# A change to a kernel

A Trainium2 kernel in raw Bass. Each change is traced through the code before it is run; then its result is given, and at the end why.

## The inputs

The reference program's inputs, by name, type and shape:

~~~text
x: float32 [128, 64, 128]
adj: int32 [128, 64, 64]
L0_gnn_W: float32 [128, 128]
L0_gnn_a: float32 [256, 1]
L0_ffn_Wg: float32 [8, 128]
L0_ffn_bg: float32 [8]
L0_ffn_W1: float32 [8, 512, 128]
L0_ffn_b1: float32 [8, 512]
L0_ffn_W2: float32 [8, 128, 512]
L0_ffn_b2: float32 [8, 128]
L1_gnn_weight: float32 [3, 128, 128]
L1_gnn_w_ih: float32 [384, 128]
L1_gnn_w_hh: float32 [384, 128]
L1_gnn_b_ih: float32 [384]
L1_gnn_b_hh: float32 [384]
L1_ffn_gate_w: float32 [128, 16]
L1_ffn_gate_b: float32 [16]
L1_ffn_w1: float32 [16, 128, 256]
L1_ffn_w2: float32 [16, 128, 256]
L1_ffn_w3: float32 [16, 256, 128]
~~~

## The kernel

This version passes the check below. Parts that the changes do not touch are left out, as marked.

~~~python
import concourse.bass as bass
from concourse import mybir
from contextlib import ExitStack
F32 = mybir.dt.float32
BF16 = mybir.dt.bfloat16
I32 = mybir.dt.int32
U32 = mybir.dt.uint32
ALU = mybir.AluOpType
ACT = mybir.ActivationFunctionType
AX = mybir.AxisListType
P = 128
GRAPHS, N, D = 128, 64, 128
TOKENS = GRAPHS * N
NT = TOKENS // P
G = 4
NG = NT // G
# ... lines 17 to 25 stand in the diff
TOPK = 2
LAYERS = 3
REGION = TOKENS + P
ROW = D + 1
class Steps:
    def __init__(self, sem, names):
        self.sem, self.names = sem, names.split()
    def upto(self, name, s):
        return s * len(self.names) + (self.names.index(name) + 1)
def wait(eng, steps, name, s):
    if type(s) is int and s < 0:
        return
    eng.wait_ge(steps.sem, steps.upto(name, s))
def alone(eng, c):
    eng.nop(nofuse=True)
def behind(at, n):
    return type(at.s) is not int or at.s >= n
class At:
    def __init__(self, i, j):
        self.i, self.j = i, j
        self.s = 2 * i + j if type(i) is int else (i * 2 + j if j >= 0 else i * 2 - (-j))
        self.b = j % 2
        k = j // 2
        self.half = i + k if type(i) is int or k >= 0 else i - (-k)
    def back(self, n):
        return self.s - n
# ... lines 52 to 58 left out
def program(nc, x, adj, gat_w, gat_wT, gat_a2, gate0_w, gate0_b, w1, b1, w2, b2,
            gnn_wT, w_ihT, w_hhT, b_ih, b_hh, gate1_w, gate1_b, w12, w3, out):
    with ExitStack() as ctx:
        def sb(name, shape, dt=F32):
            return ctx.enter_context(nc.sbuf_tensor(name, shape, dt))
        c = Shared()
        c.queue0 = nc.dram_tensor("queue0", (E0 * (REGION + P), ROW), F32, kind="Internal").ap()
# ... lines 66 to 69 left out
        c.ident = sb("ident", [P, P])
        c.before = sb("before", [P, P], BF16)
        c.ones = sb("ones", [P, P], BF16)
        c.iota_e = sb("iota_e", [P, E1 + 1])
        c.region = sb("region", [P, E1 + 1])
        c.carry = sb("carry", [P, E1])
        c.ids = sb("ids", [P, TOPK, NT], I32)
        c.prob = sb("prob", [P, TOPK, NT])
        c.half_neg = sb("half_neg", [P, G])
        c.pad = sb("pad", [P, 2 * E1, ROW])
# ... lines 80 to 84 left out
        c.gnn_w = sb("gnn_w", [D, LAYERS * D])
        c.w_ih = sb("w_ih_sb", [D, 3 * D])
        c.w_hh = sb("w_hh_sb", [D, 3 * D])
        c.w_agg = sb("w_agg", [D, LAYERS, 3 * D])
        c.b_ih = sb("b_ih_sb", [D, 3])
        c.b_hh = sb("b_hh_sb", [D, 3])
        c.gate1_w = sb("gate1_w_sb", [D, E1])
        c.gate1_b = sb("gate1_b_sb", [P, E1])
        c.filled = ctx.enter_context(nc.semaphore("filled"))
        c.half_made = ctx.enter_context(nc.semaphore("half_made"))
        c.constants_made = ctx.enter_context(nc.semaphore("constants_made"))
        with ExitStack() as stage:
            up = stage.enter_context(nc.sbuf_tensor("w1_sb", [D, E0 * H0], F32))
            down = stage.enter_context(nc.sbuf_tensor("w2_sb", [P, E0 * H0], F32))
            up_b = stage.enter_context(nc.sbuf_tensor("b1_sb", [P, E0 * H0 // P], F32))
            down_b = stage.enter_context(nc.sbuf_tensor("b2_sb", [P, E0 * D], F32))
            weights, small_weights = ((up, w1), (down, w2)), (
                (up_b[:], b1), (down_b[:], b2.partition_broadcast(P)), (c.gnn_w[:], gnn_wT), (c.w_ih[:], w_ihT),
# ... lines 103 to 106 left out
        with ExitStack() as stage:
            up = stage.enter_context(nc.sbuf_tensor("w12_sb", [D, E1 * 2 * H1], F32))
            down = stage.enter_context(nc.sbuf_tensor("w3_sb", [P, E1 * H1], F32))
# ... lines 110 to 112 left out
class Shared:
    pass
def make_constants(pool, c):
    pool.memset(c.half_neg[:], -0.5).then_inc(c.half_made, 1)
    pool.memset(c.ident[:], 0.0).then_inc(c.filled, 1)
    pool.memset(c.before[:], 1.0).then_inc(c.filled, 1)
# ... lines 119 to 127 left out
              allow_small_or_imprecise_dtypes=True)
    for k in range(TOPK):
        pool.iota(c.ids[:, k, :], pattern=[[TOPK * P, NT]], base=k, channel_multiplier=TOPK)
    pool.wait_ge(c.filled, 2)
    pool.affine_select(out=c.ident[:], in_=c.ident[:], compare_op=ALU.not_equal, fill=1.0,
                       base=0, pattern=[[-1, P]], channel_multiplier=1)
    pool.affine_select(out=c.before[:], in_=c.before[:], compare_op=ALU.is_gt, fill=0.0,
                       base=0, pattern=[[1, P]], channel_multiplier=-1).then_inc(c.constants_made, 1)
    pool.memset(c.pad[:, :, 0:D], 0.0)
    pool.iota(c.pad[:, :, D:ROW].bitcast(I32), pattern=[[P, 2 * E1], [1, 1]],
              base=TOPK * TOKENS, channel_multiplier=1)
def bc(ap, n):
    return ap.unsqueeze(len(ap.shape)).to_broadcast([*ap.shape, n])
def norm_buffers(sb, name):
    m = Shared()
    m.stats = sb(name + "_stats", [P, G, 6])
    m.mv = sb(name + "_mv", [P, G, 2])
    m.vare = sb(name + "_vare", [P, G])
    m.minus_mean = sb(name + "_minus_mean", [P, G])
    m.rstd = sb(name + "_rstd", [P, G])
    m.shift = sb(name + "_shift", [P, G])
# ... lines 149 to 153 left out
def statistics_1(v, c, m, V, at):
    alone(v, c)
    for t in range(G):
        last = v.bn_stats(m.stats[:, t, :], c.x[:, at.s * G + t, :])
    last.then_inc(V.sem, 1)
def statistics_2(v, c, m, V, at):
    wait(v, V, "stats", at.s)
    alone(v, c)
    for t in range(G):
        last = v.bn_aggr(m.mv[:, t, :], m.stats[:, t, :])
    last.then_inc(V.sem, 1)
def statistics_3(v, c, m, V, Gs, at):
    wait(v, V, "agg", at.s)
    wait(v, Gs, "shift", at.back(1))
    v.tensor_scalar(m.minus_mean[:], m.mv[:, :, 0], -1.0, None, ALU.mult)
    v.tensor_scalar(m.vare[:], m.mv[:, :, 1], EPS, None, ALU.add).then_inc(V.sem, 1)
def rstd_and_shift(pool, c, m, V, Gs, A, at):
    wait(pool, V, "vare", at.s)
    wait(pool, A, "normed", at.back(1))
    pool.tensor_tensor(m.rstd[:], m.vare[:], c.half_neg[:], ALU.pow).then_inc(Gs.sem, 1)
    wait(pool, Gs, "rstd", at.s)
    pool.tensor_tensor(m.shift[:], m.minus_mean[:], m.rstd[:], ALU.mult).then_inc(Gs.sem, 1)
def normalise(act, c, m, Gs, A, dst, at):
    wait(act, Gs, "shift", at.s)
    for t in range(G):
        last = act.activation(dst[:, t, 0:D], c.x[:, at.s * G + t, :], ACT.Identity,
                              bias=m.shift[:, t:t + 1], scale=m.rstd[:, t:t + 1])
    last.then_inc(A.sem, 1)
# ... lines 182 to 185 left out
def route_scores(v, r, V, Q, at, experts_n, gate_b):
    s = at.s
    wait(v, Q, "scored", s)
    v.tensor_tensor(r.score[:, :, 0:experts_n], r.ps_score[:, 0:G * experts_n].rearrange("p (t e) -> p t e", t=G),
                    gate_b[:, None, :].to_broadcast([P, G, experts_n]), ALU.add).then_inc(V.sem, 1)
# ... lines 191 to 195 left out
        last = v.max(r.top[b][:, t, :], r.score[:, t, 0:experts_n])
# ... lines 197 to 200 left out
        last = v.max_index(r.where[:, t, :], r.top[b][:, t, :], r.score[:, t, 0:experts_n])
# ... lines 202 to 218 left out
    carry = c.carry[:, 0:experts_n]
# ... lines 220 to 237 left out
def route_vector_3(v, c, r, V, A, at):
# ... lines 239 to 244 left out
    v.tensor_tensor(c.prob[:, 1, bass.ds(s * G, G)], r.egap[:], c.prob[:, 0, bass.ds(s * G, G)],
                    ALU.mult).then_inc(V.sem, 1)
def route_tensor(pe, c, r, V, VR, Q, at, experts_n):
    wait(pe, V, "both", at.s)
    wait(pe, VR, "carried", at.back(1))
# ... lines 250 to 255 left out
def route_buffers(sb, pb, sem, prefix, experts_n):
    r = Shared()
    r.score = sb(prefix + "score", [P, G, experts_n])
    r.top = [sb(prefix + f"top{b}", [P, G, 8]) for b in range(2)]
    r.where = sb(prefix + "where", [P, G, 8], U32)
    r.wheref = sb(prefix + "wheref", [P, G, TOPK])
    r.hot = [[sb(prefix + f"hot{k}_{b}", [P, G, experts_n]) for b in range(2)] for k in range(TOPK)]
    r.both = [sb(prefix + f"both{b}", [P, G, experts_n], BF16) for b in range(2)]
    r.rank = sb(prefix + "rank", [P, G, experts_n])
    r.pick = [sb(prefix + f"pick{k}", [P, G, experts_n]) for k in range(TOPK)]
    r.slotf = sb(prefix + "slotf", [P, TOPK, G])
    r.slots = [sb(prefix + f"slots{b}", [P, TOPK, G], U32) for b in range(2)]
    r.gap = sb(prefix + "gap", [P, G])
    r.egap = sb(prefix + "egap", [P, G])
    r.den = sb(prefix + "den", [P, G])
    r.rows = [[sb(prefix + f"rows{k}_{b}", [P, G, ROW]) for b in range(2)] for k in range(TOPK)]
    r.picked = sem(prefix + "picked")
    r.queued = [sem(prefix + f"queued{b}") for b in range(2)]
    return r
def queue_rows(pool, c, r, V, A, queue, at, first=0, last=TOPK * G):
    wait(pool, V, "slots", at.s)
    wait(pool, A, "rows_copied", at.s)
    alone(pool, c)
    for k, t in [divmod(m, G) for m in range(first, last)]:
# ... lines 280 to 298 stand in the diff
    b.held_i = sb("t_held_i", [P, experts_n], I32)
    b.count_i = sb("t_count_i", [P, experts_n], I32)
    b.count = sb("t_count", [P, experts_n])
    b.unit = sb("t_unit", [P, experts_n])
    b.upto = sb("t_upto", [P, experts_n + 1])
    b.base = sb("t_base", [P, experts_n + 1])
# ... lines 305 to 313 left out
    b.step = sem("t_step")
# ... lines 315 to 317 left out
def tile_table(v, c, b, experts_n):
    count_of = [0]
    def link(instruction):
        count_of[0] += 1
        instruction.then_inc(b.step, 1)
        v.wait_ge(b.step, count_of[0])
    def each(ap, n):
        return ap[:, None, :].to_broadcast([P, PACK, n])
    v.tensor_copy(c.carry_i[0:1, 0:experts_n], c.carry[0:1, 0:experts_n]).then_inc(b.carry_made, 1)
# ... lines 327 to 349 left out
def write_table(eng, c, b, experts_n):
    words = words_of(experts_n)
    eng.wait_ge(b.made, 1)
    eng.dma_start(c.tile_row[0:1, 0:words * PACK].rearrange("o (w q) -> o w q", q=PACK),
                  b.row_i[0:words, :]).then_inc(b.written, 16)
    eng.dma_start(c.tile_words[0:1, LEAD:LEAD + words].rearrange("o (w q) -> o w q", q=1),
                  b.word_i[0:words, :]).then_inc(b.written, 16)
def pad_queues(eng, c, b, queue, experts_n, half):
    per = experts_n // 2
    first = experts_n * REGION + half * per * P
    eng.dma_start(queue[first:first + per * P, :].rearrange("(u p) r -> p u r", p=P),
                  c.pad[:, experts_n + half * per:experts_n + (half + 1) * per, :]).then_inc(b.padded[half], 16)
    eng.wait_ge(b.carry_made, 1)
    for e in range(half, experts_n, 2):
        at = eng.value_load(c.carry_i[0:1, e:e + 1], min_val=e * REGION, max_val=e * REGION + TOKENS)
        eng.dma_start(queue[bass.ds(at, P), :], c.pad[:, e, :]).then_inc(b.padded[half], 16)
def wait_table(sp, b, experts_n):
    for half in range(2):
        sp.wait_ge(b.padded[half], 16 * (experts_n // 2 + 1))
    sp.wait_ge(b.written, 16 * 2)
def load_share(sp, weights, s, loaded):
# ... lines 371 to 376 stand in the diff
            return ctx.enter_context(nc.sbuf_tensor("a_" + name, shape, dt))
        def pb(name, shape, dt=F32):
# ... lines 379 to 641 stand in the diff
                    for t in range(G):
                        last = pe.transpose(ps_p[:, t * P:(t + 1) * P], pbd[:, t, :], c.ident[:])
# ... lines 644 to 683 stand in the diff
    pairs, layers = NG // 2, LAYERS
    with ExitStack() as ctx:
        def sb(name, shape, dt=F32):
            return ctx.enter_context(nc.sbuf_tensor("g_" + name, shape, dt))
        def pb(name, shape, dt=F32):
            return ctx.enter_context(nc.psum_tensor("g_" + name, shape, dt))
        def sem(name):
            return ctx.enter_context(nc.semaphore("g_" + name))
# ... lines 692 to 694 left out
        adj_sb = [sb(f"adj{b}", [P, G, N], I32) for b in two]
        edges = [sb(f"edges{b}", [P, G, P]) for b in two]
        head_norm, tail_norm = norm_buffers(sb, "head"), norm_buffers(sb, "tail")
        xn = sb("xn", [P, G, D])
        state = [[sb(f"state{l}_{b}", [D, GN]) for b in two] for l in range(layers + 1)]
        tok = [sb(f"tok{b}", [P, G, D]) for b in two]
        agg = [sb(f"agg{b}", [D, GN]) for b in two]
# ... lines 702 to 705 left out
        rT = sb("rT", [P, GN])
        r = route_buffers(sb, pb, sem, "q_", E1)
        table = table_buffers(sb, sem, E1)
        ps_r, ps_z = pb("ps_r", [P, GN]), pb("ps_z", [P, GN])
# ... lines 710 to 712 left out
        ps_q = pb("ps_q", [P, GN])
        ps_rows = [ps_q, ps_m]
        r.ps_score = ps_q[:, 0:G * E1]
        r.ps_rank = ps_q[:, G * E1:G * E1 + (G + 1) * E1]
        bias_made = sem("bias_made")
        next_loaded = sem("next_weights_loaded")
        arrived = [sem(f"arrived{b}") for b in two]
        s_turned, s_agged, s_gates = sem("turned"), sem("agged"), sem("gates")
        s_tok, s_aggT, s_r, s_z, s_new = sem("tok"), sem("aggT"), sem("r"), sem("z"), sem("new")
        VR = Steps(sem("v_run"), "reset cand diff scaled state")
# ... lines 723 to 725 left out
        QH, AH, GH = Steps(sem("q_head"), "turned"), Steps(sem("a_head"), "state"), Steps(sem("g_head"), "rstd shift")
        AN = Steps(sem("a_head_norm"), "normed")
        VT = Steps(sem("v_tail"), "x3 stats agg vare ids")
        VS = Steps(sem("v_scores"), "scores top where wheref hot0 hot1 both")
        VK = Steps(sem("v_ranks"), "ranked carried slot0 slot1 slots gap")
        QT1, QT2, QT3, QT4 = (Steps(sem(f"q_tail{k}"), n) for k, n in enumerate(("back", "turned", "scored", "ranked")))
# ... lines 732 to 745 left out
        def after(eng, s, u, back=0):
# ... lines 747 to 749 left out
        def after_step(eng, steps, name, u, back=0):
# ... lines 751 to 1077 left out
    def __init__(self, i, k):
        self.i, self.k = i + k // UNROLL if k >= 0 or type(i) is int else i - (-(k // UNROLL)), k % UNROLL
        self.s = self.i * UNROLL + self.k
    def done(self, back=0):
# ... lines 1082 to 1089 left out
        def sb(name, shape, dt=F32):
            return ctx.enter_context(nc.sbuf_tensor(f"e{layer}_" + name, shape, dt))
        def pb(name, shape, dt=F32):
            return ctx.enter_context(nc.psum_tensor(f"e{layer}_" + name, shape, dt))
        def sem(name):
            return ctx.enter_context(nc.semaphore(f"e{layer}_" + name))
# ... lines 1096 to 1100 left out
        ids = [sb(f"ids{k}", [P, PAIR, 1]) for k in range(UNROLL)]
        y = [sb(f"y{k}", [P, PAIR, D]) for k in range(UNROLL)]
        ps_x = [pb(f"ps_x{b}", [P, 512]) for b in range(2)]
        ps_h = [pb(f"ps_h{b}", [P, PAIR, wide]) for b in range(2)]
        ps_y = [pb(f"ps_y{b}", [P, 512]) for b in range(2)]
        arrived = [sem(f"arrived{k}") for k in range(held_pairs)]
# ... lines 1107 to 1110 left out
        def steps(eng, body, first_word=0, words=0):
# ... lines 1112 to 1136 left out
            def load(p, rows):
                if not p.first(held_pairs):
                    sp.wait_ge(ids_copied, p.done(held_pairs))
                    alone(sp, c)
                for t in range(PAIR):
                    sp.dma_start(xq[p.k % held_pairs][:, t, :], queue[bass.ds(rows[t], P), :]
                                 ).then_inc(arrived[p.k % held_pairs], 16)
# ... lines 1144 to 1292 left out
        def sem(name):
            return ctx.enter_context(nc.semaphore("o_" + name))
        y = [ctx.enter_context(nc.sbuf_tensor(f"o_y{b}", [P, G, TOPK, D], F32)) for b in range(buffers)]
        arrived = [sem(f"arrived{b}") for b in range(buffers)]
# ... lines 1297 to 1300 left out
            def load(s, b):
                sp.dma_start(y[b][:], results_of(c.result1, s)).then_inc(arrived[b], 16)
# ... lines 1303 to 1377 left out
~~~

## The check

Each version is built for the chip and then run in the instruction-level simulator with its race detector on. The run must end, and the outputs must be finite and agree with the reference within bounds. A version can fail by a data race, a semaphore race, a deadlock, NaN or inf, wrong values, a read of memory that it has not written, or a refusal by the build. The simulator fills memory that was never written with NaN and refuses most reads of bytes that still belong to an earlier tile. The race detector takes semaphore waits and drains, with what follows from them, as order. Queue order serves between TensorE's matmuls and transposes, except in the row-tile case below; on another engine it does not order a compute instruction's write after an earlier compute instruction's read, whatever the distance. It also counts as data races, when nothing orders them, two engines on one PSUM bank and 32-partition quadrant, reads included; two matmuls from different row tiles of one tiling mode into one bank and quadrant; and two Pool instructions in which different Q7 cores both read or both write the same 16 partitions, the cores being counted from each operand's start partition. A wait on an engine's compute instruction covers its earlier compute instructions. Most reads of SBUF or PSUM bytes last written under another tensor's name are refused, padding included.

## Change 1, to the kernel above

~~~diff
--- before.py
+++ after.py
@@ -17,9 +17,10 @@
 GN = G * P
 PAIR = 2
 UNROLL = 8
+TURN = 4
 PACK, BITS = 4, 4
 LEAD = 2
-NEG = -9.0e15
+NEG = -float(1 << 55)
 EPS = 1e-5
 E0, H0 = 8, 512
 E1, H1 = 16, 256
@@ -280,19 +281,6 @@
         pool.indirect_dma_start(
             out=queue, out_offset=bass.IndirectOffsetOnAxis(ap=r.slots[at.b][:, k, t:t + 1], axis=0),
             in_=r.rows[k][at.b][:, t, :], in_offset=None).then_inc(r.queued[at.b], 16)
-def five_deep(eng, body):
-    def step(i, j):
-        groups = [At(i, j - lag) for lag in range(5)]
-        if type(i) is int:
-            groups = [g if 0 <= g.s < NG else None for g in groups]
-        body(*groups)
-    for n in range(6):
-        step(n // 2, n % 2)
-    with eng.Fori(3, NG // 2) as i:
-        step(i, 0)
-        step(i, 1)
-    for n in range(4):
-        step(NG // 2, n)
 def table_buffers(sb, sem, experts_n):
     b = Shared()
     b.held = sb("t_held", [P, experts_n])
@@ -371,6 +359,27 @@
     for dst, src in weights:
         share = dst.shape[1] // NG
         sp.dma_start(dst[:, bass.ds(s * share, share)], src[:, bass.ds(s * share, share)]).then_inc(loaded, 16)
+class Group:
+    def __init__(self, i, j):
+        k = j // TURN
+        self.turn = i + k if type(i) is int or k >= 0 else i - (-k)
+        self.b = j % TURN
+        self.s = self.turn * TURN + self.b
+    def back(self, n):
+        return self.s - n
+def staged(eng, body):
+    def step(i, j):
+        groups = [Group(i, j - lag) for lag in range(5)]
+        if type(i) is int:
+            groups = [g if 0 <= g.s < NG else None for g in groups]
+        body(*groups)
+    for j in range(TURN):
+        step(0, j)
+    with eng.Fori(1, NG // TURN) as i:
+        for j in range(TURN):
+            step(i, j)
+    for j in range(4):
+        step(NG // TURN, j)
 def gat_and_routing(nc, c, x, adj, gat_w, gat_wT, gat_a2, gate_w, gate_b, weights, small_weights):
     with ExitStack() as ctx:
         def sb(name, shape, dt=F32):
@@ -379,263 +388,341 @@
             return ctx.enter_context(nc.psum_tensor("a_" + name, shape, dt))
         def sem(name):
             return ctx.enter_context(nc.semaphore("a_" + name))
-        w_sb = sb("w", [D, D + 1])
+        def norm(name):
+            m = Shared()
+            m.stats, m.mv = sb(name + "_stats", [P, G, 6]), sb(name + "_mv", [P, G, 2])
+            m.log, m.rstd, m.shift = (sb(name + n, [P, G]) for n in ("_log", "_rstd", "_shift"))
+            return m
+        w_sb = sb("w", [D, D])
         wT_sb = sb("wT", [D, D])
         a2_sb = sb("a2", [D, 2])
-        wa2_wide = sb("wa2_wide", [D, N])
+        wa_wide = [sb(f"wa{k}_wide", [D, N]) for k in range(2)]
+        ident_b = sb("ident_b", [P, P], BF16)
         gw_sb = sb("gw", [D, E0])
         gb_sb = sb("gb", [P, E0])
-        adj_sb = [sb(f"adj{b}", [P, G, N], I32) for b in range(2)]
-        neg = sb("neg", [P, G, N])
-        norm1, norm2 = norm_buffers(sb, "norm1"), norm_buffers(sb, "norm2")
-        xn, xn2 = sb("xn", [P, G, D]), sb("xn2", [P, G, D])
+        adj_sb = [sb(f"adj{b}", [P, G, N], I32) for b in range(TURN)]
+        neg = [sb(f"neg{b}", [P, G, N], BF16) for b in range(2)]
+        norm1, norm2 = norm("norm1"), norm("norm2")
+        xn = sb("xn", [P, G, D])
         xnT = sb("xnT", [P, GN])
         h = [sb(f"h{b}", [P, G, D + 1]) for b in range(2)]
         e = sb("e", [P, G, N])
         rowmax = sb("rowmax", [P, G])
         pbd = sb("pbd", [P, G, P])
-        rowsum = sb("rowsum", [P, G])
         rinv = sb("rinv", [P, G])
         pT = sb("pT", [P, GN])
         z = sb("z", [P, G, D])
-        zmin = sb("zmin", [P, G, D])
-        zexp = sb("zexp", [P, G, D])
-        act_warm = sb("act_warm", [P, 1])
+        elu = sb("elu", [P, G, D])
         xz = sb("xz", [P, G, D])
+        act_warm, eps = sb("act_warm", [P, 1]), sb("eps", [P, 1])
         rT = sb("rT", [P, GN])
-        r = route_buffers(sb, pb, sem, "r_", E0)
+        score = sb("score", [P, G, E0])
+        top = sb("top", [P, G, 8])
+        where = sb("where", [P, G, 8], U32)
+        hot = sb("hot", [P, TOPK, G, E0])
+        both = sb("both", [P, G + 1, E0], BF16)
+        rank = sb("rank", [P, G, E0])
+        pick = sb("pick", [P, TOPK, G, E0])
+        slots = [sb(f"slots{b}", [P, TOPK, G], U32) for b in range(TURN)]
+        rows = [sb(f"rows{b}", [P, TOPK, G, ROW]) for b in range(TURN)]
+        gap, den = sb("gap", [P, NT]), sb("den", [P, NT])
         table = table_buffers(sb, sem, E0)
         ps_t = pb("ps_t", [P, GN])
-        ps_h = pb("ps_h", [P, 2, GN])
-        ps_s = pb("ps_s", [P, G * N])
+        ps_h = pb("ps_h", [P, GN])
+        ps_s = pb("ps_s", [P, 512])
         ps_p = pb("ps_p", [P, GN])
-        ps_o = pb("ps_o", [P, GN])
+        ps_o = pb("ps_o", [P, 2, GN])
         ps_r = pb("ps_r", [P, GN])
-        ps_q = pb("ps_q", [P, GN])
-        r.ps_score = ps_q[:, 0:G * E0]
-        r.ps_rank = ps_q[:, G * E0:G * E0 + (G + 1) * E0]
+        ps_q = pb("ps_q", [P, 512])
+        scores_ps = ps_q[:, 0:G * E0]
+        ranks_ps = ps_q[:, G * E0:G * E0 + (G + 1) * E0]
+        half_o = ps_o[:, :, 0:2 * (D + 1)].rearrange("p b (j d) -> p b j d", j=2)
+        def halves(ap):
+            return ap.rearrange("p (b j) d -> p b j d", b=2)
         loaded, next_loaded = sem("weights_loaded"), sem("next_weights_loaded")
         small_loaded, product_made = sem("small_weights_loaded"), sem("product_made")
-        arrived = [sem(f"arrived{b}") for b in range(2)]
-        ready = sem("weights_ready")
-        VN1, VN2 = (Steps(sem(f"v_norm{k}"), "stats agg vare") for k in (1, 2))
-        GN1, GN2 = (Steps(sem(f"g_norm{k}"), "rstd shift") for k in (1, 2))
-        AN1, AN2 = (Steps(sem(f"a_norm{k}"), "normed") for k in (1, 2))
+        arrived = [sem(f"arrived{b}") for b in range(TURN)]
+        queued = [sem(f"queued{b}") for b in range(TURN)]
+        wa_made, wa_copied, fixed = sem("wa_made"), sem("wa_copied"), sem("fixed")
+        gap_exp, prob_step = sem("gap_exp"), sem("prob_step")
+        VN1, VN2 = (Steps(sem(f"v_norm{k}"), "stats agg shift") for k in (1, 2))
         VM = Steps(sem("v_mask"), "neg")
-        VA = Steps(sem("v_attend"), "e lrelu masked max centred sum rinv")
-        VU = Steps(sem("v_update"), "z zmin xz x1")
-        VS = Steps(sem("v_scores"), "ids scores top where wheref hot0 hot1 both")
-        VK = Steps(sem("v_ranks"), "ranked carried slot0 slot1 slots gap")
-        VP = Steps(sem("v_weights"), "den p0 p1")
-        AX1, AH1 = Steps(sem("a_turned"), "xnT"), Steps(sem("a_h"), "h")
-        AA, AZ = Steps(sem("a_attend"), "exp pT"), Steps(sem("a_update"), "zexp")
-        AR1, AR2 = Steps(sem("a_rows"), "rT rows_copied"), Steps(sem("a_weights"), "gap_exp")
-        QX, QA = Steps(sem("q_project"), "turned h s"), Steps(sem("q_attend"), "probs_turned mixed")
-        QR1, QR2 = Steps(sem("q_route"), "turned scored"), Steps(sem("q_ranks"), "ranked")
+        VA = Steps(sem("v_attend"), "lrelu max centred")
+        VU = Steps(sem("v_update"), "rinv z xz x1")
+        VS = Steps(sem("v_scores"), "scores ids top where hot both")
+        VK = Steps(sem("v_ranks"), "ranked carried pick slots")
+        AN1, AN2 = (Steps(sem(f"a_norm{k}"), "log rstd normed") for k in (1, 2))
+        AT, AH, AE = Steps(sem("a_turned"), "xnT"), Steps(sem("a_h"), "h"), Steps(sem("a_scores"), "e")
+        AA, AZ = Steps(sem("a_attend"), "exp pT"), Steps(sem("a_elu"), "elu")
+        AR, AC = Steps(sem("a_route"), "rT"), Steps(sem("a_rows"), "rows")
+        QX, QA = Steps(sem("q_project"), "turned h s"), Steps(sem("q_attend"), "turned mixed")
+        QR, QK = Steps(sem("q_route"), "turned scored"), Steps(sem("q_ranks"), "ranked")
         block = ctx.enter_context(nc.Block())
         @block.sync
         def _(sp):
-            def load(at, first):
+            def load(g, first):
                 if not first:
-                    sp.wait_ge(arrived[at.b], 32 * at.half)
+                    sp.wait_ge(arrived[g.b], 32 * g.turn)
                     alone(sp, c)
-                    wait(sp, VM, "neg", at.back(2))
+                    wait(sp, VM, "neg", g.back(TURN))
                     alone(sp, c)
-                rows = x[bass.ds(at.s * GN, GN), :]
-                sp.dma_start(c.x[:, bass.ds(at.s * G, G), :],
-                             rows.rearrange("(t p) d -> p t d", p=P)).then_inc(arrived[at.b], 16)
-                sp.dma_start(adj_sb[at.b][:], adj[bass.ds(at.s * GN, GN), :]
-                             .rearrange("(t p) d -> p t d", p=P)).then_inc(arrived[at.b], 16)
-                if behind(at, 2):
-                    load_share(sp, weights, at.back(2), next_loaded)
-            load(At(0, 0), True)
-            for dst, src in ((w_sb[:, 0:D], gat_w), (wT_sb[:], gat_wT), (a2_sb[:], gat_a2), (gw_sb[:], gate_w),
+                sp.dma_start(c.x[:, bass.ds(g.s * G, G), :],
+                             x[bass.ds(g.s * GN, GN), :].rearrange("(t p) d -> p t d", p=P)).then_inc(arrived[g.b], 16)
+                sp.dma_start(adj_sb[g.b][:], adj[bass.ds(g.s * GN, GN), :]
+                             .rearrange("(t p) d -> p t d", p=P)).then_inc(arrived[g.b], 16)
+                if not first:
+                    load_share(sp, weights, g.back(TURN), next_loaded)
+            load(Group(0, 0), True)
+            for dst, src in ((wT_sb[:], gat_wT), (a2_sb[:], gat_a2), (w_sb[:], gat_w), (gw_sb[:], gate_w),
                              (gb_sb[:], gate_b.partition_broadcast(P))):
                 sp.dma_start(dst, src).then_inc(loaded, 16)
-            load(At(0, 1), True)
+            for j in range(1, TURN):
+                load(Group(0, j), True)
             for dst, src in small_weights:
                 sp.dma_start(dst, src).then_inc(small_loaded, 16)
-            with sp.Fori(1, NG // 2) as i:
-                load(At(i, 0), False)
-                load(At(i, 1), False)
-            for s in (NG - 2, NG - 1):
+            with sp.Fori(1, NG // TURN) as i:
+                for j in range(TURN):
+                    load(Group(i, j), False)
+            for s in range(NG - TURN, NG):
                 load_share(sp, weights, s, next_loaded)
-            sp.wait_ge(loaded, 16 * 5)
             sp.wait_ge(next_loaded, 16 * NG * len(weights))
             pad_queues(sp, c, table, c.queue0, E0, 0)
             wait_table(sp, table, E0)
-            for b in range(2):
-                sp.wait_ge(r.queued[b], 16 * TOPK * G * (NG // 2))
+            for b in range(TURN):
+                sp.wait_ge(queued[b], 16 * TOPK * G * (NG // TURN))
         @block.gpsimd
         def _(pool):
             make_constants(pool, c)
             def body(g0, g1, g2, g3, g4):
                 if g4:
-                    queue_rows(pool, c, r, VK, AR1, c.queue0, g4, 0, 3)
-                if g0:
-                    rstd_and_shift(pool, c, norm1, VN1, GN1, AN1, g0)
-                if g4:
-                    queue_rows(pool, c, r, VK, AR1, c.queue0, g4, 3, 5)
-                if g2:
-                    rstd_and_shift(pool, c, norm2, VN2, GN2, AN2, g2)
-                if g4:
-                    queue_rows(pool, c, r, VK, AR1, c.queue0, g4, 5, 8)
-            five_deep(pool, body)
+                    wait(pool, VK, "slots", g4.s)
+                    wait(pool, AC, "rows", g4.s)
+                    alone(pool, c)
+                    for k in range(TOPK):
+                        for t in range(G):
+                            pool.indirect_dma_start(
+                                out=c.queue0,
+                                out_offset=bass.IndirectOffsetOnAxis(ap=slots[g4.b][:, k, t:t + 1], axis=0),
+                                in_=rows[g4.b][:, k, t, :], in_offset=None).then_inc(queued[g4.b], 16)
+            staged(pool, body)
         @block.vector
         def _(v):
+            v.memset(eps[:], EPS)
+            for b in range(2):
+                v.memset(h[b][:, :, D:D + 1], 1.0)
+            v.memset(both[:], 0.0)
+            v.memset(pbd[:], 0.0).then_inc(fixed, 1)
             v.wait_ge(c.constants_made, 1)
-            v.tensor_copy(c.carry[:], c.region[:, 0:E1])
-            v.memset(pbd[:], 0.0)
-            def finish_weights():
-                v.wait_ge(ready, 1)
-                v.tensor_copy(w_sb[:, D:D + 1], ps_t[:, 0:1])
-                v.tensor_copy(wa2_wide[:], ps_t[:, 1:2].to_broadcast([D, N])).then_inc(ready, 1)
+            v.tensor_copy(ident_b[:], c.ident[:])
+            v.tensor_copy(c.carry[:], c.region[:, 0:E1]).then_inc(fixed, 1)
+            def copy_products():
+                v.wait_ge(wa_made, 1)
+                for k in range(2):
+                    last = v.tensor_copy(wa_wide[k][:], ps_t[:, k:k + 1].to_broadcast([D, N]))
+                last.then_inc(wa_copied, 1)
+            def stats(m, V, s):
+                for t in range(G):
+                    last = v.bn_stats(m.stats[:, t, :], c.x[:, s * G + t, :])
+                last.then_inc(V.sem, 1)
+            def aggregate(m, V, s):
+                wait(v, V, "stats", s)
+                alone(v, c)
+                for t in range(G):
+                    last = v.bn_aggr(m.mv[:, t, :], m.stats[:, t, :])
+                last.then_inc(V.sem, 1)
+            def shift(m, V, A, s):
+                wait(v, A, "rstd", s)
+                v.scalar_tensor_tensor(out=m.shift[:], in0=m.mv[:, :, 0], scalar=-1.0, in1=m.rstd[:],
+                                       op0=ALU.mult, op1=ALU.mult).then_inc(V.sem, 1)
             def body(g0, g1, g2, g3, g4):
                 if g2:
-                    xs = c.x[:, bass.ds(g2.s * G, G), :]
                     wait(v, QA, "mixed", g2.s)
-                    wait(v, VA, "rinv", g2.s)
-                    v.tensor_tensor(z[:], ps_o[:].rearrange("p (t d) -> p t d", t=G), bc(rinv[:], D),
+                    v.reciprocal(halves(rinv[:].unsqueeze(2)), half_o[:, :, :, D:D + 1]).then_inc(VU.sem, 1)
+                if g0:
+                    v.wait_ge(arrived[g0.b], 32 * g0.turn + 32)
+                    alone(v, c)
+                    stats(norm1, VN1, g0.s)
+                if g2:
+                    wait(v, VU, "rinv", g2.s)
+                    wait(v, AZ, "elu", g2.back(1))
+                    v.tensor_tensor(halves(z[:]), half_o[:, :, :, 0:D], halves(bc(rinv[:], D)),
                                     ALU.mult).then_inc(VU.sem, 1)
-                if g0:
-                    v.wait_ge(arrived[g0.b], 32 * g0.half + 32)
-                    statistics_1(v, c, norm1, VN1, g0)
-                if g2:
-                    wait(v, VU, "z", g2.s)
-                    v.tensor_scalar(zmin[:], z[:], 0.0, None, ALU.min).then_inc(VU.sem, 1)
-                if g0:
-                    statistics_2(v, c, norm1, VN1, g0)
-                if g2:
-                    v.scalar_tensor_tensor(out=xz[:], in0=z[:], scalar=0.0, in1=xs,
-                                           op0=ALU.max, op1=ALU.add).then_inc(VU.sem, 1)
-                if g0:
-                    statistics_3(v, c, norm1, VN1, GN1, g0)
-                    if type(g0.s) is int and g0.s == 0:
-                        finish_weights()
-                if g2:
-                    wait(v, VU, "xz", g2.s)
-                    wait(v, AZ, "zexp", g2.s)
-                    v.scalar_tensor_tensor(out=xs, in0=zexp[:], scalar=-1.0, in1=xz[:],
-                                           op0=ALU.add, op1=ALU.add).then_inc(VU.sem, 1)
                 if g1:
-                    wait(v, AH1, "h", g1.s)
-                    wait(v, QX, "s", g1.s)
-                    wait(v, AA, "exp", g1.back(1))
-                    v.tensor_tensor(e[:], ps_s[:].rearrange("p (t n) -> p t n", t=G), bc(h[g1.b][:, :, D], N),
-                                    ALU.add).then_inc(VA.sem, 1)
-                if g2:
-                    wait(v, VU, "x1", g2.s)
-                    statistics_1(v, c, norm2, VN2, g2)
-                if g1:
-                    wait(v, VA, "e", g1.s)
+                    wait(v, AE, "e", g1.s)
                     v.scalar_tensor_tensor(out=e[:], in0=e[:], scalar=0.2, in1=e[:], op0=ALU.mult,
                                            op1=ALU.max).then_inc(VA.sem, 1)
-                if g2:
-                    statistics_2(v, c, norm2, VN2, g2)
+                if g0:
+                    aggregate(norm1, VN1, g0.s)
                 if g1:
                     wait(v, VA, "lrelu", g1.s)
-                    wait(v, VM, "neg", g1.s)
-                    v.tensor_tensor(e[:], e[:], neg[:], ALU.add).then_inc(VA.sem, 1)
-                if g2:
-                    statistics_3(v, c, norm2, VN2, GN2, g2)
-                if g1:
-                    wait(v, VA, "masked", g1.s)
                     v.tensor_reduce(rowmax[:], e[:], AX.X, ALU.max).then_inc(VA.sem, 1)
                 if g0:
-                    v.tensor_scalar(neg[:], adj_sb[g0.b][:], 0.0, NEG, ALU.is_le, ALU.mult).then_inc(VM.sem, 1)
+                    if type(g0.s) is int and g0.s == 0:
+                        copy_products()
+                    if type(g0.s) is not int or g0.s >= 2:
+                        wait(v, QX, "s", g0.back(2))
+                    v.tensor_scalar(neg[g0.b % 2][:], adj_sb[g0.b][:], 0.0, NEG, ALU.is_le, ALU.mult).then_inc(VM.sem, 1)
                 if g1:
                     wait(v, VA, "max", g1.s)
                     v.tensor_tensor(e[:], e[:], bc(rowmax[:], N), ALU.subtract).then_inc(VA.sem, 1)
+                if g0:
+                    shift(norm1, VN1, AN1, g0.s)
                 if g3:
-                    if behind(g3, 2):
-                        v.wait_ge(r.queued[g3.b], 16 * TOPK * G * g3.half)
-                    for k in range(TOPK):
-                        last = v.tensor_copy(r.rows[k][g3.b][:, :, D:ROW].bitcast(I32),
-                                             c.ids[:, k, bass.ds(g3.s * G, G)].unsqueeze(2))
+                    wait(v, QR, "scored", g3.s)
+                    v.tensor_tensor(score[:], scores_ps.rearrange("p (t e) -> p t e", t=G),
+                                    gb_sb[:, None, :].to_broadcast([P, G, E0]), ALU.add).then_inc(VS.sem, 1)
+                    v.tensor_copy(rows[g3.b][:, :, :, D:ROW].bitcast(I32),
+                                  c.ids[:, :, bass.ds(g3.s * G, G)].unsqueeze(3)).then_inc(VS.sem, 1)
+                if g2:
+                    wait(v, VU, "z", g2.s)
+                    xs = c.x[:, bass.ds(g2.s * G, G), :]
+                    v.scalar_tensor_tensor(out=xz[:], in0=z[:], scalar=-1.0, in1=xs,
+                                           op0=ALU.max, op1=ALU.add).then_inc(VU.sem, 1)
+                if g3:
+                    wait(v, VS, "scores", g3.s)
+                    alone(v, c)
+                    for t in range(G):
+                        last = v.max(top[:, t, :], score[:, t, :])
                     last.then_inc(VS.sem, 1)
-                    route_scores(v, r, VS, QR1, g3, E0, gb_sb[:])
-                    route_best(v, c, r, VS, g3, E0)
-                    route_hot(v, c, r, VS, QR2, g3, E0)
-                if g1:
-                    wait(v, AA, "exp", g1.s)
-                    v.tensor_reduce(rowsum[:], pbd[:], AX.X, ALU.add).then_inc(VA.sem, 1)
-                    wait(v, VA, "sum", g1.s)
-                    v.reciprocal(rinv[:], rowsum[:]).then_inc(VA.sem, 1)
-                if g4:
-                    route_vector_3(v, c, r, VP, AR2, g4)
+                if g2:
+                    wait(v, VU, "xz", g2.s)
+                    wait(v, AZ, "elu", g2.s)
+                    v.scalar_tensor_tensor(out=xs, in0=elu[:], scalar=1.0, in1=xz[:],
+                                           op0=ALU.min, op1=ALU.add).then_inc(VU.sem, 1)
                 if g3:
-                    route_ranks(v, c, r, VK, QR2, g3, E0)
-                    route_slots(v, r, VK, None, g3)
-            five_deep(v, body)
+                    wait(v, VS, "top", g3.s)
+                    alone(v, c)
+                    for t in range(G):
+                        last = v.max_index(where[:, t, :], top[:, t, :], score[:, t, :])
+                    last.then_inc(VS.sem, 1)
+                if g2:
+                    wait(v, VU, "x1", g2.s)
+                    alone(v, c)
+                    stats(norm2, VN2, g2.s)
+                if g3:
+                    wait(v, VS, "where", g3.s)
+                    v.tensor_tensor(hot[:], c.iota_e[:, None, None, 0:E0].to_broadcast([P, TOPK, G, E0]),
+                                    bc(where[:, :, 0:TOPK].rearrange("p t k -> p k t"), E0),
+                                    ALU.is_equal).then_inc(VS.sem, 1)
+                if g2:
+                    aggregate(norm2, VN2, g2.s)
+                if g3:
+                    v.tensor_tensor(gap[:, bass.ds(g3.s * G, G)], top[:, :, 1], top[:, :, 0], ALU.subtract)
+                    wait(v, VS, "hot", g3.s)
+                    v.tensor_tensor(both[:, 0:G, :], hot[:, 0, :, :], hot[:, 1, :, :], ALU.add).then_inc(VS.sem, 1)
+                if g2:
+                    shift(norm2, VN2, AN2, g2.s)
+                if g3:
+                    carry = c.carry[:, 0:E0]
+                    wait(v, QK, "ranked", g3.s)
+                    wait(v, VK, "carried", g3.back(1))
+                    v.tensor_tensor(rank[:], ranks_ps[:, 0:G * E0].rearrange("p (t e) -> p t e", t=G),
+                                    carry[:, None, :].to_broadcast([P, G, E0]), ALU.add).then_inc(VK.sem, 1)
+                    wait(v, VK, "ranked", g3.s)
+                    v.tensor_tensor(carry, ranks_ps[:, G * E0:(G + 1) * E0], carry, ALU.add).then_inc(VK.sem, 1)
+                    v.tensor_tensor(pick[:], hot[:], rank[:, None, :, :].to_broadcast([P, TOPK, G, E0]),
+                                    ALU.mult).then_inc(VK.sem, 1)
+                    wait(v, VK, "pick", g3.s)
+                    with nc.allow_low_precision(reason="one term of each sum is not zero, a whole number"):
+                        v.tensor_reduce(slots[g3.b][:], pick[:], AX.X, ALU.add).then_inc(VK.sem, 1)
+            staged(v, body)
             tile_table(v, c, table, E0)
+            v.wait_ge(gap_exp, 1)
+            v.tensor_scalar(den[:], gap[:], 1.0, None, ALU.add).then_inc(prob_step, 1)
+            v.wait_ge(prob_step, 1)
+            v.reciprocal(c.prob[:, 0, :], den[:]).then_inc(prob_step, 1)
+            v.wait_ge(prob_step, 2)
+            v.tensor_tensor(c.prob[:, 1, :], gap[:], c.prob[:, 0, :], ALU.mult)
         @block.scalar
         def _(act):
             act.wait_ge(c.half_made, 1)
+            act.preload_act_table_set("natural_log_exp_and_others")
             act.activation(act_warm[:], c.half_neg[:, 0:1], ACT.Exp)
-            act.wait_ge(ready, 2)
+            act.wait_ge(fixed, 1)
+            def inverse_std(m, V, A, s):
+                wait(act, V, "agg", s)
+                act.activation(m.log[:], m.mv[:, :, 1], ACT.Ln, bias=eps[:]).then_inc(A.sem, 1)
+                wait(act, A, "log", s)
+                act.activation(m.rstd[:], m.log[:], ACT.Exp, scale=-0.5).then_inc(A.sem, 1)
+            def normalise_to(dst, m, s):
+                for t in range(G):
+                    last = act.activation(dst[:, t, 0:D], c.x[:, s * G + t, :], ACT.Identity,
+                                          bias=m.shift[:, t:t + 1], scale=m.rstd[:, t:t + 1])
+                return last
             def body(g0, g1, g2, g3, g4):
                 if g2:
-                    wait(act, VU, "zmin", g2.s)
-                    act.activation(zexp[:], zmin[:], ACT.Exp).then_inc(AZ.sem, 1)
+                    wait(act, VU, "z", g2.s)
+                    wait(act, VU, "x1", g2.back(1))
+                    act.activation(elu[:], z[:], ACT.Exp, bias=1.0).then_inc(AZ.sem, 1)
+                if g0:
+                    inverse_std(norm1, VN1, AN1, g0.s)
                 if g3:
-                    wait(act, QR1, "turned", g3.s)
-                    act.activation(rT[:], ps_r[:], ACT.Copy).then_inc(AR1.sem, 1)
-                    if behind(g3, 2):
-                        act.wait_ge(r.queued[g3.b], 16 * TOPK * G * g3.half)
-                    wait(act, AN2, "normed", g3.s)
-                    for k in range(TOPK):
-                        last = act.activation(r.rows[k][g3.b][:, :, 0:D], xn2[:], ACT.Copy)
-                    last.then_inc(AR1.sem, 1)
+                    wait(act, QR, "turned", g3.s)
+                    act.activation(rT[:], ps_r[:], ACT.Copy).then_inc(AR.sem, 1)
                 if g1:
                     wait(act, VA, "centred", g1.s)
+                    wait(act, QA, "turned", g1.back(1))
+                    alone(act, c)
                     for q in range(2):
-                        rows = slice(q * N, (q + 1) * N)
-                        last = act.activation(pbd[rows, :, q * N:(q + 1) * N], e[rows, :, :], ACT.Exp)
+                        cells = slice(q * N, (q + 1) * N)
+                        last = act.activation(pbd[cells, :, q * N:(q + 1) * N], e[cells, :, :], ACT.Exp)
                     last.then_inc(AA.sem, 1)
                 if g0:
+                    wait(act, VN1, "shift", g0.s)
                     wait(act, QX, "turned", g0.back(1))
-                    normalise(act, c, norm1, GN1, AN1, xn, g0)
+                    alone(act, c)
+                    normalise_to(xn, norm1, g0.s).then_inc(AN1.sem, 1)
                 if g1:
-                    wait(act, QA, "probs_turned", g1.s)
+                    wait(act, QA, "turned", g1.s)
                     act.activation(pT[:], ps_p[:], ACT.Copy).then_inc(AA.sem, 1)
                 if g0:
                     wait(act, QX, "turned", g0.s)
-                    act.activation(xnT[:], ps_t[:], ACT.Copy).then_inc(AX1.sem, 1)
+                    act.activation(xnT[:], ps_t[:], ACT.Copy).then_inc(AT.sem, 1)
+                if g3:
+                    wait(act, AN2, "normed", g3.s)
+                    act.activation(rows[g3.b][:, 1, :, 0:D], rows[g3.b][:, 0, :, 0:D], ACT.Copy).then_inc(AC.sem, 1)
                 if g2:
-                    wait(act, AR1, "rows_copied", g2.back(1))
-                    normalise(act, c, norm2, GN2, AN2, xn2, g2)
+                    inverse_std(norm2, VN2, AN2, g2.s)
+                    wait(act, VN2, "shift", g2.s)
+                    if type(g2.s) is not int or g2.s >= TURN:
+                        act.wait_ge(queued[g2.b], 16 * TOPK * G * g2.turn)
+                    alone(act, c)
+                    normalise_to(rows[g2.b][:, 0, :, :], norm2, g2.s).then_inc(AN2.sem, 1)
                 if g0:
                     wait(act, QX, "h", g0.s)
-                    act.activation(h[g0.b][:].rearrange("p (b j) d -> p b (j d)", b=2), ps_h[:, :, 0:2 * (D + 1)],
-                                   ACT.Copy).then_inc(AH1.sem, 1)
-                if g3:
-                    wait(act, VK, "gap", g3.s)
-                    act.activation(r.egap[:], r.gap[:], ACT.Exp).then_inc(AR2.sem, 1)
-            five_deep(act, body)
+                    wait(act, QA, "mixed", g0.back(2))
+                    act.activation(h[g0.b % 2][:, :, 0:D], ps_h[:].rearrange("p (t d) -> p t d", t=G), ACT.Copy,
+                                   bias=-1.0).then_inc(AH.sem, 1)
+                    wait(act, QX, "s", g0.s)
+                    act.activation(e[:], ps_s[:, 0:G * N].rearrange("p (t n) -> p t n", t=G), ACT.Copy
+                                   ).then_inc(AE.sem, 1)
+            staged(act, body)
             pad_queues(act, c, table, c.queue0, E0, 1)
             write_table(act, c, table, E0)
             act.wait_ge(product_made, 1)
             for l in range(LAYERS):
-                act.activation(c.w_agg[:, l, :], (ps_t, ps_p, ps_o)[l][:, 0:3 * D], ACT.Copy)
+                act.activation(c.w_agg[:, l, :], (ps_t, ps_p, ps_h)[l][:, 0:3 * D], ACT.Copy)
+            wait(act, VS, "both", NG - 1)
+            act.activation(gap[:], gap[:], ACT.Exp).then_inc(gap_exp, 1)
         @block.tensor
         def _(pe):
-            pe.wait_ge(c.constants_made, 1)
+            pe.wait_ge(fixed, 2)
             pe.wait_ge(loaded, 16 * 5)
-            pe.matmul(ps_t[:, 0:2], wT_sb[:], a2_sb[:], start=True, stop=True).then_inc(ready, 1)
-            pe.wait_ge(ready, 2)
+            pe.matmul(ps_t[:, 0:2], wT_sb[:], a2_sb[:], start=True, stop=True).then_inc(wa_made, 1)
+            pe.wait_ge(wa_copied, 1)
             def body(g0, g1, g2, g3, g4):
                 if g3:
                     wait(pe, AN2, "normed", g3.s)
-                    wait(pe, AR1, "rT", g3.back(1))
+                    wait(pe, AR, "rT", g3.back(1))
                     for t in range(G):
-                        last = pe.transpose(ps_r[:, t * P:(t + 1) * P], xn2[:, t, :], c.ident[:])
-                    last.then_inc(QR1.sem, 1)
-                    wait(pe, AR1, "rT", g3.s)
+                        last = pe.transpose(ps_r[:, t * P:(t + 1) * P], rows[g3.b][:, 0, t, 0:D], c.ident[:])
+                    last.then_inc(QR.sem, 1)
+                    wait(pe, AR, "rT", g3.s)
                     wait(pe, VK, "carried", g3.back(1))
                     for t in range(G):
-                        last = pe.matmul(r.ps_score[:, t * E0:(t + 1) * E0], rT[:, t * P:(t + 1) * P], gw_sb[:],
+                        last = pe.matmul(scores_ps[:, t * E0:(t + 1) * E0], rT[:, t * P:(t + 1) * P], gw_sb[:],
                                          start=True, stop=True)
-                    last.then_inc(QR1.sem, 1)
+                    last.then_inc(QR.sem, 1)
                 if g1:
                     wait(pe, AA, "exp", g1.s)
                     wait(pe, AA, "pT", g1.back(1))
@@ -644,40 +731,54 @@
                     last.then_inc(QA.sem, 1)
                 if g0:
                     wait(pe, AN1, "normed", g0.s)
-                    wait(pe, AX1, "xnT", g0.back(1))
+                    wait(pe, AT, "xnT", g0.back(1))
                     for t in range(G):
                         last = pe.transpose(ps_t[:, t * P:(t + 1) * P], xn[:, t, :], c.ident[:])
                     last.then_inc(QX.sem, 1)
-                if g3:
-                    route_tensor(pe, c, r, VS, VK, QR2, g3, E0)
                 if g1:
                     wait(pe, AA, "pT", g1.s)
+                    wait(pe, AH, "h", g1.s)
                     wait(pe, VU, "z", g1.back(1))
                     for t in range(G):
-                        last = pe.matmul(ps_o[:, t * P:(t + 1) * P], pT[:, t * P:(t + 1) * P],
-                                         h[g1.b][:, t, 0:D], start=True, stop=True)
+                        last = pe.matmul(half_o[:, t // 2, t % 2, :], pT[:, t * P:(t + 1) * P],
+                                         h[g1.b % 2][:, t, :], start=True, stop=True)
                     last.then_inc(QA.sem, 1)
                 if g0:
-                    wait(pe, AX1, "xnT", g0.s)
-                    wait(pe, AH1, "h", g0.back(1))
+                    wait(pe, AT, "xnT", g0.s)
+                    wait(pe, AH, "h", g0.back(1))
                     for t in range(G):
-                        last = pe.matmul(ps_h[:, t // 2, (t % 2) * (D + 1):(t % 2 + 1) * (D + 1)],
-                                         xnT[:, t * P:(t + 1) * P], w_sb[:], start=True, stop=True)
-                    last.then_inc(QX.sem, 1)
-                if g0:
-                    wait(pe, VA, "e", g0.back(1))
-                    for q in range(2):
-                        last = pe.matmul(ps_s[q * N:(q + 1) * N, :], wa2_wide[:],
-                                         xnT[:].rearrange("p (t q n) -> p t q n", t=G, q=2)[:, :, q, :],
+                        last = pe.matmul(ps_h[:, t * D:(t + 1) * D], xnT[:, t * P:(t + 1) * P], w_sb[:],
                                          start=True, stop=True)
                     last.then_inc(QX.sem, 1)
-            five_deep(pe, body)
+                if g3:
+                    wait(pe, VS, "both", g3.s)
+                    pe.matmul(ranks_ps, c.before[:], both[:].rearrange("p t e -> p (t e)"), start=True, stop=False)
+                    for u in range(G):
+                        last = pe.matmul(ranks_ps[:, (u + 1) * E0:(G + 1) * E0].rearrange("p (t e) -> p t e", e=E0),
+                                         c.ones[:], both[:, u:u + 1, :].to_broadcast([P, G - u, E0]),
+                                         start=False, stop=(u == G - 1))
+                    last.then_inc(QK.sem, 1)
+                if g0:
+                    wait(pe, VM, "neg", g0.s)
+                    wait(pe, AE, "e", g0.back(1))
+                    for q in range(2):
+                        pe.matmul(ps_s[q * N:(q + 1) * N, 0:G * N], wa_wide[1][:],
+                                  xnT[:].rearrange("p (t q n) -> p t q n", t=G, q=2)[:, :, q, :],
+                                  start=True, stop=False)
+                    for q in range(2):
+                        for t in range(G):
+                            pe.matmul(ps_s[q * N:(q + 1) * N, t * N:(t + 1) * N],
+                                      xnT[:, t * P + q * N:t * P + (q + 1) * N], wa_wide[0][:],
+                                      start=False, stop=False)
+                    pe.matmul(ps_s[:, 0:G * N], ident_b[:], neg[g0.b % 2][:].rearrange("p t n -> p (t n)"),
+                              start=False, stop=True).then_inc(QX.sem, 1)
+            staged(pe, body)
             pe.wait_ge(small_loaded, 16 * len(small_weights))
-            wait(pe, AX1, "xnT", NG - 1)
+            wait(pe, AT, "xnT", NG - 1)
             wait(pe, AA, "pT", NG - 1)
-            wait(pe, VU, "z", NG - 1)
+            wait(pe, AH, "h", NG - 1)
             for l in range(LAYERS):
-                last = pe.matmul((ps_t, ps_p, ps_o)[l][:, 0:3 * D], c.gnn_w[:, l * D:(l + 1) * D], c.w_ih[:],
+                last = pe.matmul((ps_t, ps_p, ps_h)[l][:, 0:3 * D], c.gnn_w[:, l * D:(l + 1) * D], c.w_ih[:],
                                  start=True, stop=True)
             last.then_inc(product_made, 1)
 def gru_and_routing(nc, c, adj, weights):
~~~

### Trace

1. Hunks in the diff's order.
- Constants: `TURN = 4`; `NEG` becomes -2^55, a power of two, exact in the new BF16 `neg`.
- `five_deep` removed; `Group` and `staged` added, with four slots (`b = j % 4`), `NG = 16`, `Fori(1, 4)`.
- Stage buffers: `adj_sb`, `slots`, `rows`, `arrived`, `queued` four deep; `neg`, `h` two deep; new `wa_wide`, `ident_b`, `elu`, `eps`, `both`, `gap`, `den`; `ps_o` takes two banks, `ps_h` one; semaphores `wa_made`, `wa_copied`, `fixed`, `gap_exp`, `prob_step`.
- Sync: four loads ahead, `loaded` wait dropped.
- Pool: only the scatter into `queue0`.
- Vector: memsets first, new statistics, ELU and routing inline, probabilities at the end.
- Scalar: rstd by `Ln`/`Exp`, new copy of `ps_s` into `e`, `normalise_to` into `rows`.
- Tensor: scores and mask accumulated in `ps_s`, ranks in `ps_q`, `w_agg` product into `ps_h`.

2. Loop indices. Step n carries g0 = n, g1 = n-1, up to g4 = n-4. In the loop, `Group(i, -1)`: k = -1, turn = i-1, b = 3, s = 4i-1. The tail `step(4, j)` keeps g1 = 15 at j = 0 and g4 = 15 at j = 3. In the loop g4.s ≥ 0 and `g0.back(2)` ≥ 2. `arrived[b]` reaches 32·(turn+1); `queued[b]` ends at 16·8·4 = 512, matching the final wait. Shares 0..11 load in the loop and 12..15 after it. These counts agree.

3. Space. PSUM: `ps_t` 1, `ps_h` 1, `ps_s` 1, `ps_p` 1, `ps_o` 2, `ps_r` 1, `ps_q` 1: 8 banks. `half_o[:, t//2, t%2, :]` is 129 columns inside one bank. `rows` grows from 8256 to 16512 bytes and `adj_sb` by 2048, while `xn2`, `zmin` (2048 each) go; the SBUF total cannot be formed from the printed lines.

4. Values. `h` holds h-1 with a ones column, so `z` = z0-1 after division by the row sum. `elu = exp(z+1) = exp(z0)`; `xz = max(z0-1, -1) + x`; `min(elu, 1) + xz` equals x+z0 for z0 > 0 and x+exp(z0)-1 otherwise. The mask now enters before the leaky ReLU, giving about 0.2·NEG, still zero after `Exp`. In `ps_s` each `start=True` matmul writes 64 partitions, two quadrants of its own; the Trainium skill, "PSUM — Partial Sum Buffer", states that groups in different quadrants of a bank are independent, so both halves accumulate. All contractions use 128 rows, so no row tiles arise.

5. First writers. `eps`, the ones columns, `both` and `pbd` precede `.then_inc(fixed, 1)`; Scalar waits `fixed ≥ 1`. Could the `carry` increment meet that wait instead? It comes from a later Vector instruction, which covers the earlier ones; Tensor waits for 2. `gb_sb` is read after "scored", behind Tensor's `loaded ≥ 80`. Two Vector writes carry no increment of their own: the `gap` slice is covered by the "both" increment after it, and Scalar waits `wait(act, VS, "both", NG - 1)`; `c.carry` reaches Vector's first read through `fixed ≥ 2` on Tensor and `wait(v, QK, "ranked", 0)`.

6. The new Scalar write of `e`. Step n ends with `act.activation(e[:], ps_s...)` for g0 = n. Its earlier readers for group n-1 are Vector's lrelu, reduce and subtract, then Scalar's own `activation(pbd[cells...], e[cells...], ACT.Exp)`. Vector is covered by `wait(act, VA, "centred", g1.s)`. Is Scalar's own read of `e` ordered before its write, queue order not serving? After the `Exp` (AA "exp", n-1), Tensor runs `wait(pe, AA, "exp", g1.s)`, the transposes, and increments QA "turned"; Scalar then runs `wait(act, QA, "turned", g1.s)` before the `pT` copy, ahead of the `e` write. The chain closes it. `ps_s` rewriting is held by `wait(pe, AE, "e", g0.back(1))`.

7. norm1 buffers. `stats(norm1, n)` overwrites what `aggregate` n-1 read. Vector's `shift` n-1 waited AN1 "rstd" n-1, which followed `wait(act, V, "agg", s)`: closed. `mv` at `aggregate` n against `shift` n-1: `wait(v, V, "stats", s)` covers earlier Vector instructions. `m.shift` rewritten at n against Scalar's `normalise_to` n-1: `wait(v, A, "rstd", s)` is on a later Scalar instruction. `m.rstd` rewritten on Scalar at n: `wait(act, A, "log", s)` covers the earlier normalise, and "agg" n covers Vector's `shift` n-1. `m.log` at n against the `Exp` read at n-1: Vector waited "rstd" n-1 before "agg" n. norm2 has the same chain.

8. ELU buffers. `rinv` written at g2 = s against the `z` read at s-1: Vector waited VU "z" s-1 in the previous step. `z` against `elu` read: `wait(v, AZ, "elu", g2.back(1))`; against the `xz` read: `wait(v, VU, "rinv", g2.s)`. `elu` rewritten behind "x1" s-1. `xz` rewritten behind "z" s. `ps_o` is rewritten behind `wait(pe, VU, "z", g1.back(1))`, covering the reciprocal too. `h[g0.b % 2]` waits QA "mixed" n-2. `neg` waits QX "s" n-2; `adj_sb` waits VM "neg" s-4.

9. Bank `ps_q`, shared by scores and ranks. Scores s wait VK "carried" s-1, the last ranks read. Ranks s wait VS "both" s, after the scores read. Vector's ranks read waits QK. The score matmuls do not accumulate, and the ranks group opens with `start=True`. `both[:, G, :]` stays zero, so column block 4 is the sum of `ones` products, the carry. Legal and ordered.

10. `rows` and `slots` reuse. Vector writes ids into `rows[g3.b]` and later `slots[g3.b]` with no `queued` wait of its own. For s = 4: Scalar waits `queued[0] ≥ 128·1` before normalising group 4, Tensor waits AN2 "normed" 4, Vector waits QR "scored" 4 before both writes. Closed through that chain. Scalar's copy into `rows[b][:, 1]` follows "normed" s. Pool waits VK "slots" (covering ids) and AC "rows". Can `queued[0] ≥ 128` be met by group 4's own DMAs? They need "slots" 4, which lies behind this wait.

11. Routing temporaries on Vector. `score` rewrite follows "where" s-1; `top` rewrite against the `gap` read s-1 follows `wait(v, VS, "scores", s)`; `where` follows "top" s; `hot` against `pick` s-1 follows "pick" s-1; `rank` likewise; `pick` against the reduce s-1 follows `wait(v, VK, "ranked", g3.s)`; `both` against Tensor follows QK "ranked" s-1. `rowmax` and `pbd` are held by "lrelu" and QA "turned" back(1). The `pick` read of `hot` follows "hot" s.

12. Cycles. In step n Vector's ranks wait needs Tensor's ranks, which needs "both" (earlier on Vector), "xnT", "pT" and "normed", all fed by Vector work earlier in the step. Scalar's late `wait(act, VN2, "shift")` precedes Vector's ranks wait. Scalar's `queued` wait for g2 needs group n-6, scattered at step n-2. No cycle appears.

13. Operands. `is_equal` takes an fp32 and a U32 input, `max` reads 8 columns, `Copy` takes an immediate `bias=-1.0`, `Exp` takes `bias=1.0`, BF16 and fp32 matmuls share one group; whether the builder accepts each, the Trainium skill does not say.

14. Every traced reuse ends in a wait. The riskiest access is Vector's write into `rows[g3.b]` and `slots[g3.b]`, closed by Scalar's `act.wait_ge(queued[g2.b], ...)` through "normed" and "scored". A refusal over step 13 or SBUF space is the remaining possibility. The version is expected to pass.

Verdict before the run: it passes the check (chance of passing: 62 in 100).

### Result

The version failed with a data race.

~~~text
RaceCondition: Single-core race (core 0)
READ(pad) without proper synchronization with prior op WRITE(pad) which is Pool instruction #22, but this READ is only synchronized with Pool instructions through #21. The current op is SDMA packets on HWDGE queue of SP (qSPDynamicHW) engines 0,1,2,3,4,5,6,7,8,9,10,11,12,13,14,15 (#78 on engine 0).
Prior Instruction I-330 :  PL Memset out=[dt.float32@pad_set:[[4128, 128], [129, 32], [1, 128]]] mode=Const constant=0 
Current Instruction I-244 :  SP DMACopy wait:S[a_next_weights_loaded]>=512 out=[dt.float32@queue0_set+8586240:[[129, 128], [16512, 4], [1, 129]]] in=[dt.float32@pad_set+1032:[[4128, 128], [129, 4], [1, 129]]] queue=qSPDynamicHW mode=Copy oob_is_err=True cce_op=AluOpType.bypass single_packet=False ant_dge_precooked=True  update:S[a_t_padded0]+=16
~~~

## Trying a fix

The message says that the SP copy from `pad` to `queue0` is ordered after Pool only through #21, while the memset of `pad` is #22. In `make_constants` the last increment, `constants_made`, sits on the `affine_select` just before that memset; the memset and the `iota` of `pad` signal nothing. Before the change, `rstd_and_shift` on Pool incremented `rstd` and `shift` after both writes, and these reached SP and Scalar through the norm waits. Moving that work to Scalar and Vector left Pool only scatters and removed the cover. The SP wait `next_loaded >= 512` counts weight DMAs alone. A repair needs a signal on the last `pad` write, which also covers the memset, and a wait before each reader. Both readers, SP and Scalar, go through `pad_queues`, so one wait there serves both halves.

~~~diff
--- before.py
+++ after.py
@@ -95,4 +95,5 @@
         c.half_made = ctx.enter_context(nc.semaphore("half_made"))
         c.constants_made = ctx.enter_context(nc.semaphore("constants_made"))
+        c.pad_made = ctx.enter_context(nc.semaphore("pad_made"))
         with ExitStack() as stage:
             up = stage.enter_context(nc.sbuf_tensor("w1_sb", [D, E0 * H0], F32))
@@ -137,5 +138,5 @@
     pool.memset(c.pad[:, :, 0:D], 0.0)
     pool.iota(c.pad[:, :, D:ROW].bitcast(I32), pattern=[[P, 2 * E1], [1, 1]],
-              base=TOPK * TOKENS, channel_multiplier=1)
+              base=TOPK * TOKENS, channel_multiplier=1).then_inc(c.pad_made, 1)
 def bc(ap, n):
     return ap.unsqueeze(len(ap.shape)).to_broadcast([*ap.shape, n])
@@ -344,4 +345,5 @@
                   b.word_i[0:words, :]).then_inc(b.written, 16)
 def pad_queues(eng, c, b, queue, experts_n, half):
+    eng.wait_ge(c.pad_made, 1)
     per = experts_n // 2
     first = experts_n * REGION + half * per * P
~~~

`pad_made` reaches 1 only after the `iota`, and a wait on it covers the earlier memset, so all copies from `pad` on SP and Scalar are ordered. Pool runs the `iota` before any scatter and waits there on no other engine, so no cycle arises. If `pad_queues` serves the later stage too, the semaphore still holds 1. It costs one semaphore. The main risk is a second fault that this race hid, since the run stopped near the end of the stage. Chance of passing: 77 in 100.

The patched version passed the check.

The run confirms that the `pad_made` wait, with its increment on the `iota`, removes the race and that the check finds no second fault behind it; the patched version was not run on a chip. The patch cures the fault with one real order for both printed calls of `pad_queues`, and it gives up no part of the change. Whether a later stage calls `pad_queues` rests on left-out lines, as the forecast's "If" allows.

## Why change 1 failed

The check's rule decides: a wait on an engine's compute instruction covers its earlier compute instructions, and no later ones. The passing kernel's order ran from `Gs.sem` through Vector's `wait(v, Gs, "shift", at.back(1))` and SP's `wait(sp, VM, "neg", at.back(2))`. SP now stands behind some `queued` completions through Scalar, Tensor and Vector, but the message shows that these do not count as cover.

Whether a chip would show harm was not tested. The Trainium skill, "GPSIMD Engine Reference", states that consecutive Pool instructions are no barrier between Q7 cores. For the check, a finished scatter does not by itself show that the memset has finished, although the memset is issued many groups earlier.

The trace in hindsight. Step 1 recorded "Pool: only the scatter into `queue0`", and no later step listed the orders that left with `rstd_and_shift`. Steps 7 and 8 derived chains for the stage's own buffers. Step 5, "First writers", never reached `c.pad`. Its sentence "Two Vector writes carry no increment of their own" is also false: the copy into `c.carry` carries `.then_inc(fixed, 1)`, while the copy into `ident_b` and the memsets of `eps`, of the ones columns and of `both` carry none and are covered by later `fixed` increments. No step visited `pad_queues`, although both calls stand in the diff as context lines.

The printed `pad_queues` shows its first `dma_start` with no wait ahead of it. Asking which increment on a Pool compute instruction SP's waits still reach would have given `constants_made` as the latest, with both `c.pad` writes after it. Step 14's "Every traced reuse ends in a wait" held only for the traced set, so its claim that a refusal over step 13 or SBUF space was the remaining possibility was false. The counts in steps 2, 3, 10 and 12 recount correctly. The doubts in step 13 were not faults, since the patched version keeps those operands and passed.

To carry over. When a change removes the last semaphore increments on an engine's compute instructions, list every earlier write of that engine that has no increment of its own, unchanged setup code included, and rebuild the chain to each reader. Completions of DMAs that the engine issues later did not count as cover here.
